# A change to a kernel

A Trainium2 kernel in raw Bass. Each change is traced through the code before it is run; then its result is given, and at the end why.

## The inputs

From the reference program:

~~~python
kernel_name = 'mk_lm_tower_d1_tok_ids768_r4_a3f2ce'
~~~

The reference program's inputs, by name, type and shape:

~~~text
x: int32 [8, 256]
L0_tok_emb: float32 [8000, 192]
L0_tok_Wq: float32 [64, 192]
L0_tok_bq: float32 [192]
L0_tok_Wk: float32 [64, 192]
L0_tok_bk: float32 [192]
L0_tok_Wv: float32 [64, 192]
L0_tok_bv: float32 [192]
L0_tok_Wf: float32 [192, 192]
L0_tok_bf: float32 [192]
L0_tok_g1: float32 [192]
L0_tok_b1: float32 [192]
L0_tok_g2: float32 [192]
L0_tok_b2: float32 [192]
L0_attn_Wq: float32 [192, 192]
L0_attn_Wk: float32 [192, 192]
L0_attn_Wv: float32 [192, 192]
L0_attn_Wo: float32 [192, 192]
L0_attn_proj: float32 [64, 16]
L0_ffn_ln1_g: float32 [192]
L0_ffn_ln1_b: float32 [192]
L0_ffn_qkv_w: float32 [192, 576]
L0_ffn_qkv_b: float32 [576]
L0_ffn_proj_w: float32 [192, 192]
L0_ffn_proj_b: float32 [192]
L0_ffn_ln2_g: float32 [192]
L0_ffn_ln2_b: float32 [192]
L0_ffn_gate_w: float32 [192, 8]
L0_ffn_w1: float32 [8, 192, 768]
L0_ffn_b1: float32 [8, 768]
L0_ffn_w2: float32 [8, 768, 192]
L0_ffn_b2: float32 [8, 192]
~~~

## The kernel

This version passes the check below. Parts that the changes do not touch are left out, as marked.

~~~python
from contextlib import ExitStack
import numpy as np
import concourse.bass as bass
from concourse import mybir
F32 = mybir.dt.float32
BF16 = mybir.dt.bfloat16
I32 = mybir.dt.int32
ALU = mybir.AluOpType
ACT = mybir.ActivationFunctionType
AX = mybir.AxisListType.X
B, S, D, V = 8, 256, 192, 8000
T = B * S
H, HD = 12, 16
G, J = 3, 4
DC = D // 3
C1 = D - 128
M = 64
E, HID = 8, 768
HT = HID // 128
NT = T // 128
QT_ = S // 128
CH = 512
NCH = T // CH
TK = 2
TILES = TK * NT + E - 1
UN = 6
TURNS = (TILES - TILES % UN) // UN
ROW = D + 2
LAYERS = 2
LAYER_LINKS = 90
STEPS = B * G
BN_EPS, LN_EPS, RF_EPS = 1e-5, 1e-5, 1e-4
class Chain:
    def __init__(self, eng, sem):
        self.eng, self.sem, self.base, self.k = eng, sem, 0, 0
    def put(self, ins):
        ins.then_inc(self.sem, 1)
        self.k += 1
    def wait(self):
        self.eng.wait_ge(self.sem, self.base + self.k)
    def link(self, ins):
        self.put(ins)
        self.wait()
    def enter(self, i, per):
        saved = self.base, self.k
        self.base, self.k = i * per + self.base + self.k, 0
        return saved, per
    def leave(self, mark, turns):
        (base, k), per = mark
        assert self.k == per, (self.k, per)
        self.base, self.k = base, k + turns * per
def build(nc, a, out):
    with ExitStack() as ctx:
        def sb(name, shape, dt=F32):
            return ctx.enter_context(nc.sbuf_tensor(name, shape, dt))
        def sem(name):
            return ctx.enter_context(nc.semaphore(name))
        PS = ctx.enter_context(nc.psum_tensor("PS", [128, 8, CH], F32))
# ... lines 59 to 63 left out
        upper = sb("upper", [128, 128])
        ones = sb("ones", [128, 128])
        token_no = sb("token_no", [128, NT], I32)
        marks = sb("marks", [128, NT + TILES])
# ... lines 68 to 121 left out
        def carve(n, dt=F32):
            flat = w2_s[:].rearrange("p e t d -> p (e t d)")[:, carved[0]:carved[0] + n]
            carved[0] += n
            assert carved[0] <= E * HT * D
            return flat if dt == F32 else flat.bitcast(dt)
        QT = carve(3 * S).rearrange("p (k q) -> p k q", k=3)
        QTb = carve(S, BF16).rearrange("p (k q) -> p k q", k=2)
        KM = carve(3 * J * S).rearrange("p (k j q) -> p k j q", k=3, j=J)
        KMb = carve(J * S, BF16).rearrange("p (k j q) -> p k j q", k=2, j=J)
        VA = carve(2 * QT_ * G * J * 32).rearrange("p (k t g j d) -> p k t g j d", k=2, t=QT_, g=G, j=J)
        rmax = carve(QT_ * J * 16, BF16).rearrange("p (t j d) -> p t j d", t=QT_, j=J)
        FW = QT_ * H * M
        early = w1_1_all[:].rearrange("p e n -> p (e n)")
        P = early[:, 0:8 * QT_ * S].rearrange("p (n j t q) -> p n j t q", n=4, j=2, t=QT_)
        KP, QP = (early[:, n * FW:(n + 1) * FW].rearrange("p (t h m) -> p t h m", t=QT_, h=H) for n in range(2))
        QPT = early[:, 2 * FW:3 * FW].rearrange("p (q t n) -> p q t n", t=QT_, n=128)
        QK = early[:, 3 * FW:4 * FW].rearrange("p (g k q) -> p g k q", g=G, k=2)
        av, rsum, on = (early[:, 4 * FW - (n + 1) * S:4 * FW - n * S] for n in range(3))
# ... lines 140 to 143 left out
        HB = sb("HB", [128, 2 * HT * CH])
# ... lines 145 to 148 left out
        SQ = carve(G * 2 * S).rearrange("p (g k q) -> p g k q", g=G, k=2)
        VB = carve(QT_ * D).rearrange("p (t d) -> p t d", t=QT_)
# ... lines 151 to 154 left out
        CTX = carve(2 * H * HD).rearrange("p (n h d) -> p n h d", h=2, d=HD)
# ... lines 156 to 159 left out
        CT = HB[:, 6 * S:6 * S + 384]
# ... lines 161 to 164 left out
        def area(t, at, *dims):
            n = int(np.prod(dims))
            names = " ".join(f"d{k}" for k in range(len(dims)))
            return t[:, at:at + n].rearrange(f"p ({names}) -> p {names}", **{f"d{k}": v for k, v in enumerate(dims)})
        XR = area(HB, 0, NT, ROW)
        RUN = NT * ROW
# ... lines 171 to 180 left out
        XT = area(xT0, 2 * HID, 2, 2, 128)
        XL = area(HB, RUN + 2 * HID, UN, ROW)
        HD_ = area(nT0, 0, 2, HT, 128)
        YS = area(nT0, 2 * HID, 2, D)
        B1S = sb("B1S", [128, 2, HT])
        slots_d = nc.dram_tensor("slots_d", (TILES * 128, ROW), F32).ap()
        sums_d = nc.dram_tensor("sums_d", (T + 128, D), F32).ap()
        names = """idx_in const_in tok_in weights_in moe_in pad_done out_done
            idx_ready dve_set pool_set pool_turn dve_step emb_sum emb_ps emb_ev h_ready
            in_ready proj_ps v_ps qkv_ev v_ev cast_done smax_ps smax_red mT_ps aug_done st_ps p_ready av_ps av_ev regrouped o_done
            bn_var bn_root bn1_done ffn_ps lnm_ps ln_cent ln_sq lnv_ps ln_root ln_inv ln_all ln_norm ln_aff
            rf_v rf_vev rf_qk rf_qkev rf_diag rf_dgT_ev rf_dgT rf_diagev rf_dd rf_fmax rf_stT rf_std rf_stb rf_stbev
# ... lines 193 to 201 left out
        consts = [(ident, a["c_ident"]), (head_half, a["c_head_half"]),
                  (pos, a["c_pos"].rearrange("(t p) d -> p t d", p=128)), (expert_no, a["c_expert_no"]),
                  (upper, a["c_upper"]), (ones, a["c_ones"]), (token_no, a["c_token_no"]), (marks, a["c_marks"]),
                  (quarter, a["c_quarter"]), (regroup, a["c_regroup"])]
        pads = []
        def by_head(w):
            return w.rearrange("c (g j d) -> c g j d", g=G, j=J)
# ... lines 209 to 219 left out
        def bias_cols(t, v):
            return [(t[32 * j:32 * j + HD, :], v.rearrange("(g j d) -> j d g", g=G, j=J)[j]) for j in range(J)]
# ... lines 222 to 225 left out
        def row(v):
            return v.rearrange("(a d) -> a d", a=1)
        def cols(t, k, v):
            return [(t[:, k, 0:1], v[0:128].rearrange("(p a) -> p a", a=1)),
                    (t[0:C1, k, 1:2], v[128:D].rearrange("(p a) -> p a", a=1))]
# ... lines 231 to 250 left out
        TOK_ZEROED = 3
        DVE_SETS = len(zeroed) + 2
        MEMSETS = 9
        TOK_IN = 16 * (len(tok_plain) + len(tok_heads))
        WEIGHTS_IN = 16 * (len(plain) + len(heads))
        @block.sync
        def _(sp):
# ... lines 258 to 260 left out
            sp.dma_start(tok_kb[:], a["c_kones"]).then_inc(s["pad_done"], 16)
            sp.dma_start(ff_kb[:], a["c_kones"]).then_inc(s["pad_done"], 16)
            for dst, src in tok_plain:
                sp.dma_start(dst, src).then_inc(s["tok_in"], 16)
            sp.wait_ge(s["pad_done"], 32)
            sp.wait_ge(s["dve_set"], TOK_ZEROED)
            for dst, src in tok_heads:
                sp.dma_start(dst, src).then_inc(s["tok_in"], 16)
            for dst, src in plain:
                sp.dma_start(dst, src).then_inc(s["weights_in"], 16)
            sp.wait_ge(s["dve_set"], len(zeroed))
            for dst, src in heads:
                sp.dma_start(dst, src).then_inc(s["weights_in"], 16)
            for dst, src in moe:
                sp.dma_start(dst, src).then_inc(s["moe_in"], 16)
            sp.dma_start(slots_d.rearrange("(n p) c -> p n c", p=128),
                         a["c_empty"][:, None, :].broadcast_to([128, TILES, ROW])).then_inc(s["fill_done"], 16)
            sp.dma_start(sums_d[T:], a["c_empty"][:, 0:D]).then_inc(s["fill_done"], 16)
            sp.wait_ge(s["o_done"], (LAYERS + 1) * STEPS)
            for dst, src in late:
                sp.dma_start(dst, src).then_inc(s["moe_in"], 16)
            sp.wait_ge(s["sum_ev"], NT)
            sp.dma_start(sums_d[0:T].rearrange("(t p) d -> p t d", p=128), rows[:]).then_inc(s["sums_in"], 16)
            sp.wait_ge(s["fill_done"], 32)
            sp.wait_ge(s["scatter_a"], 16 * NT)
            sp.wait_ge(s["scatter_b"], 16 * NT)
            def load(n, c):
                sp.dma_start(XL[:, c, :], slots_d[bass.ds(n * 128, 128), :]).then_inc(tile_in[c], 16)
            for c in range(UN):
                load(c, c)
            with sp.Fori(0, TURNS - 1) as i:
                for c in range(UN):
                    sp.wait_ge(s["y_free"], i * UN + (c + 3))
                    load(i * UN + (c + UN), c)
            for n in range(UN * TURNS, TILES):
                sp.wait_ge(s["y_free"], n - UN + 3)
                load(n, n % UN)
            sp.wait_ge(s["y_added"], 16 * TILES)
            sp.dma_start(out.rearrange("b s d -> (b s) d"), sums_d[0:T]).then_inc(s["out_done"], 16)
            sp.wait_ge(s["out_done"], 16)
        @block.gpsimd
        def _(pool):
            sets = ((mean_w[:], 1.0 / D), (ones12[:], 1.0), (eps_t[:], BN_EPS), (VA, 1.0), (rmax, 0.0), (CTX, 0.0),
                    (KM, 0.0), (bn_g[64:, :, 1:2], 0.0), (bn_b[64:, :, 1:2], 0.0))
            assert len(sets) == MEMSETS
            for k, (t, v) in enumerate(sets):
                if k == MEMSETS - 3:
                    pool.wait_ge(s["idx_ready"], 1)
                    for n in range(NT):
                        pool.indirect_dma_start(rows[:, n, :], None, a["L0_tok_emb"],
                                                bass.IndirectOffsetOnAxis(ap=idx_a[:, n:n + 1], axis=0))\
                            .then_inc(rows_in[n // QT_], 16)
                if k:
                    pool.wait_ge(s["pool_set"], k)
                nc.gpsimd.memset(t, v).then_inc(s["pool_set"], 1)
            pool.wait_ge(s["pool_set"], MEMSETS)
            def then(value, name):
                pool.wait_ge(s[name], value)
                pool.sem_inc(s["pool_turn"], 1)
            def copy_in(src0, src1, b, slot):
                cols = bass.ds(b * S, S)
                nc.gpsimd.tensor_copy(in0[:, slot, :], src0[:, cols]).then_inc(s["in_ready"], 1)
                nc.gpsimd.tensor_copy(in1[:, slot, :], src1[:, cols]).then_inc(s["in_ready"], 1)
            def attention(src0, src1, s0):
                def turn(c, i):
                    then(5 * s0 + 30 * i + (5 * c + 1), "qkv_ev")
                    nc.gpsimd.tensor_copy(QTb[:, c % 2, :], QT[:, c % 3, :]).then_inc(s["cast_done"], 1)
                    then(5 * s0 + 30 * i + (5 * c + 5), "qkv_ev")
                    nc.gpsimd.tensor_copy(KMb[:, c % 2], KM[:, c % 3]).then_inc(s["cast_done"], 1)
                    if c % G == 0 and c // G + 1 < B:
                        copy_in(src0, src1, 2 * i + c // G + 1, (c // G + 1) % 2)
                for c in range(3):
                    turn(c, 0)
                with pool.Fori(0, 3) as i:
                    for c in range(3, 9):
                        turn(c, i)
                for c in range(21, STEPS):
                    turn(c, 0)
            with pool.Fori(0, LAYERS) as l:
                then(l * (2 * NCH) + 2 * NCH, "h_ready")
                attention(hT0, hT1, l * STEPS)
            pool.wait_ge(s["ln_norm"], 2 * NCH)
            pool.sem_inc(s["rf_done"], 1)
            def rf_add(b):
                for k, (x, n) in enumerate(((hT0, 128), (hT1, C1))):
                    dst = x[0:n, bass.ds(b * S, S)]
                    nc.gpsimd.tensor_tensor(dst, dst, yT[0:n, S * k:S * k + S], ALU.add).then_inc(s["rf_done"], 1)
            copy_in(nT0, nT1, 0, 0)
            pool.wait_ge(s["rf_v"], 1)
            copy_in(nT0, nT1, 1, 0)
            with pool.Fori(0, B - 2) as b:
                then(b + 2, "rf_v")
                copy_in(nT0, nT1, b + 2, 0)
                then(b * 2 + 3, "rf_yev")
                rf_add(b)
            for b in (B - 2, B - 1):
                pool.wait_ge(s["rf_yev"], b * 2 + 3)
                rf_add(b)
            pool.wait_ge(s["ln_aff"], 2 * NCH)
            attention(nT0, nT1, LAYERS * STEPS)
            pool.wait_ge(s["fill_done"], 32)
            pool.wait_ge(s["slots_done"], 1)
            for k in range(TK):
                pool.wait_ge(s["meta_done"], k + 1)
                for t in range(NT):
                    if k == 0:
                        pool.wait_ge(s["xr_ev"], t + 1)
                    pool.indirect_dma_start(slots_d, bass.IndirectOffsetOnAxis(ap=slot[:, k, t:t + 1], axis=0),
                                            XR[:, t, :], None).then_inc(s["scatter_b" if k else "scatter_a"], 16)
            pool.wait_ge(s["sums_in"], 16)
            def add_tile(n, c):
                then(n + 3, "y_scaled")
                pool.indirect_dma_start(sums_d, bass.IndirectOffsetOnAxis(ap=XL[:, c, D:D + 1].bitcast(I32), axis=0),
                                        YS[:, c % 2, :], None, compute_op=ALU.add).then_inc(s["y_added"], 16)
                pool.wait_ge(s["y_added"], n * 16 + 16)
                pool.sem_inc(s["y_free"], 1)
            pool.sem_inc(s["y_free"], 2)
            with pool.Fori(0, TURNS) as i:
                for c in range(UN):
                    add_tile(i * UN + c, c)
            for n in range(UN * TURNS, TILES):
                add_tile(n, n % UN)
        @block.tensor
        def _(pe):
            pe.sem_inc(s["y_ps"], 2)
            pe.wait_ge(s["const_in"], 16 * len(consts))
            for b in range(B):
                pe.wait_ge(s["emb_sum"], b + 1)
                if b >= 4:
                    pe.wait_ge(s["emb_ev"], 2 * (b - 3))
                for t in range(QT_):
                    pe.transpose(PS[:, 2 * (b % 4), 128 * t:128 * t + 128], rows[:, QT_ * b + t, 0:128], ident[:])
                    last = pe.transpose(PS[0:C1, 2 * (b % 4) + 1, 128 * t:128 * t + 128], rows[:, QT_ * b + t, 128:D],
                                        ident[:])
                last.then_inc(s["emb_ps"], 1)
            def proj(c, step, wq, wk, batch2):
                g, pb = c % G, (c // G) % 2
                if c % G == 0:
                    pe.wait_ge(s["in_ready"], batch2)
                if c > 0:
                    pe.wait_ge(s["qkv_ev"], 5 * step)
                ins = (in0[:, pb, :], in1[:, pb, :])
                for w, lo in ((wq, 0), (wk, S)):
                    for n, (wt, ch) in enumerate(w):
                        last = pe.matmul(PS[:, 6, lo:lo + S], wt[:, g].rearrange("c j d -> c (j d)"),
                                  ins[ch][0:wt.shape[0]], start=n == 0, stop=n == len(w) - 1)
                last.then_inc(s["proj_ps"], 1)
            def proj_v(c, step, wv):
                pb = (c // G) % 2
                ins = (in0[:, pb, :], in1[:, pb, :])
                if c > 0:
                    pe.wait_ge(s["smax_red"], 4 * step)
                for t in range(QT_):
                    for n, (wt, ch) in enumerate(wv):
                        last = pe.matmul(PS[:, 5, D * t:D * t + D], ins[ch][0:wt.shape[0], 128 * t:128 * t + 128],
                                         wt[:], start=n == 0, stop=n == len(wv) - 1)
                last.then_inc(s["v_ps"], 1)
            def smax(c, step, batch, half):
                p = c % 2
                if half == 0:
                    pe.wait_ge(s["cast_done"], 2 * (step + 1))
                for j in (2 * half, 2 * half + 1):
                    if j == 0 and c > 0:
                        pe.wait_ge(s["aug_done"], step)
                    if j == 1 and c % G == 0:
                        pe.wait_ge(s["v_ev"], batch)
                    if j >= 2:
                        pe.wait_ge(s["smax_red"], 4 * step + j - 1)
                    for t in range(QT_):
                        last = pe.matmul(PS[:, 4 + j % 2, S * t:S * t + S],
                                         QTb[:, p, 128 * t:128 * t + 128], KMb[:, p, j, :], start=True, stop=True)
                    last.then_inc(s["smax_ps"], 1)
            def turn_max(c, step):
                pe.wait_ge(s["smax_red"], 4 * (step + 1))
                for t in range(QT_):
                    last = pe.transpose(PS[:, 4, :].bitcast(BF16)[:, 128 * t:128 * t + 128],
                                        rmax[:, t].rearrange("p j d -> p (j d)"), ident_b[:])
                last.then_inc(s["mT_ps"], 1)
            def scores(c, step, h):
                if c > 0:
                    pe.wait_ge(s["p_ready"], 2 * step + h - 1)
                if h == 0:
                    pe.wait_ge(s["aug_done"], step + 1)
                for t in range(QT_):
                    for j in (2 * h, 2 * h + 1):
                        last = pe.matmul(PS[:, j, S * t:S * t + S], KM[:, c % 3, j, 128 * t:128 * t + 128],
                                         QT[:, c % 3, :], start=True, stop=True)
                last.then_inc(s["st_ps"], 1)
            def weigh(c, step, batch):
                if c > 0:
                    pe.wait_ge(s["o_done"], step)
                pe.wait_ge(s["p_ready"], 2 * (step + 1))
                pe.wait_ge(s["v_ev"], batch)
                for t in range(QT_):
                    for j in range(J):
                        last = pe.matmul(PS[32 * j:32 * j + 32, 7, 0:S], VA[:, (c // G) % 2, t, c % G, j, :],
                                         P[:, 2 * (c % 2) + j // 2, j % 2, t, :], start=t == 0, stop=t == QT_ - 1,
                                         skip_group_check=True)
                last.then_inc(s["av_ps"], 1)
            def group(step):
                pe.wait_ge(s["av_ev"], step + 1)
                pe.matmul(PS[:, 7, S:2 * S], regroup, av, start=True, stop=True).then_inc(s["regrouped"], 1)
            def attention(s0, b0, v0, wq, wk, wv):
                def pj(c, i):
                    proj(c, s0 + 6 * i + c, wq, wk, 2 * (b0 + 2 * i + c // G + 1))
                def turn(c, i):
                    step = s0 + 6 * i + c
                    n1, w1 = (c + 1, step + 1, v0 + 2 * i + ((c + 1) // G + 1)), (c - 1, step - 1, v0 + 2 * i + ((c - 1) // G + 1))
                    scores(c, step, 0)
                    if c + 1 < STEPS:
                        smax(*n1, 0)
                    if c + 2 < STEPS:
                        pj(c + 2, i)
                    scores(c, step, 1)
                    if c + 1 < STEPS:
                        smax(*n1, 1)
                    if c > 0:
                        weigh(*w1)
                    if c + 1 < STEPS:
                        turn_max(c + 1, step + 1)
                    if c > 0:
                        group(step - 1)
                    if c + 2 < STEPS and (c + 2) % G == 0:
                        proj_v(c + 2, step + 2, wv)
                pj(0, 0)
                proj_v(0, s0, wv)
                pj(1, 0)
                smax(0, s0, v0 + 1, 0)
                smax(0, s0, v0 + 1, 1)
                turn_max(0, s0)
                for c in range(3):
                    turn(c, 0)
                with pe.Fori(0, 3) as i:
                    for c in range(3, 9):
                        turn(c, i)
                for c in range(21, STEPS):
                    turn(c, 0)
                weigh(STEPS - 1, s0 + STEPS - 1, v0 + B)
                group(s0 + STEPS - 1)
            def linear(w0, w1, x0, x1, done, ready=None):
                for c in range(NCH):
                    cs = slice(CH * c, CH * c + CH)
                    if ready:
                        pe.wait_ge(s[ready[0]], ready[1] + 2 * (c + 1))
                    for k, (lo, n) in enumerate(((0, 128), (128, C1))):
                        pe.matmul(PS[0:n, 2 * c + k, :], w0[:, lo:lo + n], x0[:, cs], start=True, stop=False)
                        pe.matmul(PS[0:n, 2 * c + k, :], w1[:, lo:lo + n], x1[:, cs], start=False, stop=True)\
                          .then_inc(s[done], 1)
            def layer_norm(x0, x1, n, src_ready=None):
                def spread(c):
                    pe.wait_ge(s["ln_inv"], n * NCH + c + 1)
                    for q in range(4):
                        last = pe.matmul(PS[:, 4 + c, 128 * q:128 * q + 128], quarter[:, q], rstd[:, c, :], start=True, stop=True)
                    last.then_inc(s["ln_all"], 1)
                def means(c):
                    cs = slice(CH * c, CH * c + CH)
                    if src_ready:
                        name, at, per = src_ready
                        pe.wait_ge(s[name], at + per * c)
                    pe.matmul(PS[:, c, :], mean_w[:], x0[:, cs], start=True, stop=False)
                    pe.matmul(PS[:, c, :], mean_w[0:C1, :], x1[0:C1, cs], start=False, stop=True).then_inc(s["lnm_ps"], 1)
                def variances(c):
                    pe.wait_ge(s["ln_sq"], 2 * (n * NCH + c + 1))
                    for k, rows_k in enumerate((128, C1)):
                        for q in range(4):
                            last = pe.matmul(PS[32 * q:32 * q + 32, 4 + c, 0:128], mean_w[0:rows_k, 0:32],
                                             sq[0:rows_k, c % 2, k, 128 * q:128 * q + 128], start=k == 0, stop=k == 1,
                                             skip_group_check=True)
                    last.then_inc(s["lnv_ps"], 1)
                means(0)
                means(1)
                means(2)
                variances(0)
                means(3)
                variances(1)
                spread(0)
                variances(2)
                spread(1)
                variances(3)
                spread(2)
                spread(3)
            pe.wait_ge(s["tok_in"], TOK_IN)
            pe.wait_ge(s["dve_set"], DVE_SETS)
            pe.wait_ge(s["pool_set"], MEMSETS)
            with pe.Fori(0, LAYERS) as l:
                attention(l * STEPS, l * B, l * B, [(tok_wq, 0)], [(tok_wk, 0)], [(tok_wv, 1)])
                linear(tok_wf0, tok_wf1, hT0, hT1, "ffn_ps", ("bn1_done", l * (2 * NCH)))
            pe.wait_ge(s["weights_in"], WEIGHTS_IN)
            layer_norm(hT0, hT1, 0, ("h_ready", LAYERS * 2 * NCH + 2, 2))
            IN0 = 2 * B * LAYERS
            PAIRS = H // 2
            def rf_proj_qk(b, g, bank):
                for k, (wa, wb) in enumerate(((rf_wq0, rf_wq1), (rf_wk0, rf_wk1))):
                    pe.matmul(PS[:, bank, S * k:S * k + S], wa[:, g].rearrange("c j d -> c (j d)"), in0[:, 0, :],
                              start=True, stop=False)
                    last = pe.matmul(PS[:, bank, S * k:S * k + S], wb[:, g].rearrange("c j d -> c (j d)"),
                                     in1[0:C1, 0, :], start=False, stop=True)
                last.then_inc(s["rf_qk"], 1)
            def rf_values():
                for t in range(QT_):
                    ts = slice(128 * t, 128 * t + 128)
                    pe.matmul(PS[:, 7, D * t:D * t + D], in0[:, 0, ts], rf_wv0[:], start=True, stop=False)
                    last = pe.matmul(PS[:, 7, D * t:D * t + D], in1[0:C1, 0, ts], rf_wv1[:], start=False, stop=True)
                last.then_inc(s["rf_v"], 1)
            def rf_squares():
                for g in range(G):
                    last = pe.matmul(PS[32 * g:32 * g + 32, 6, :], head_half[:], SQ[:, g].rearrange("p k q -> p (k q)"),
                                     start=True, stop=True, skip_group_check=True)
                last.then_inc(s["rf_diag"], 1)
            def rf_turn_squares(b):
                pe.wait_ge(s["rf_dgT_ev"], b + 1)
                for n in range(2 * QT_):
                    last = pe.transpose(PS[:, 4, 96 * n:96 * n + 96], diagT[:, 128 * n:128 * n + 128], ident[0:96, 0:96])
                last.then_inc(s["rf_dgT"], 1)
            def rf_features(k):
                for t in range(QT_):
                    for g in range(G):
                        blk = G * t + g
                        last = pe.matmul(PS[:, 3 * (1 - k) + blk // 2, S * (blk % 2):S * (blk % 2) + S],
                                         QK[:, g, k, 128 * t:128 * t + 128], rf_proj[:].rearrange("p j m -> p (j m)"),
                                         start=True, stop=True)
                last.then_inc(s["rf_dd"], 1)
            def rf_turn(b, more):
# ... lines 584 to 601 left out
                for blk in range(2 * PAIRS // 4):
                    for t, k in [(t, k) for t in range(QT_) for k in range(4)]:
                        n, p, r = 4 * blk + k, (4 * blk + k) % PAIRS, 32 * k
                        last = pe.matmul(PS[r:r + 32, 6, 128 * blk:128 * blk + 128],
                                         VB[:, t, 32 * p:32 * p + 32] if n < PAIRS else ones[:, 0:32],
                                         KP[:, t, 2 * p:2 * p + 2, :].rearrange("p h m -> p (h m)"),
                                         start=t == 0, stop=t == QT_ - 1, skip_group_check=True)
# ... lines 609 to 661 left out
            pe.wait_ge(s["ln_aff"], 2 * NCH)
            attention(LAYERS * STEPS, B * LAYERS + B, B * LAYERS, [(ff_wq0, 0), (ff_wq1, 1)], [(ff_wk0, 0), (ff_wk1, 1)],
                      [(ff_wv0, 0), (ff_wv1, 1)])
            pe.wait_ge(s["o_done"], (LAYERS + 1) * STEPS)
            linear(ff_wp0, ff_wp1, oT0, oT1, "xp_ps")
            layer_norm(xT0, xT1, 3, ("x2_done", 2, 2))
# ... lines 668 to 677 left out
            def turn_x(t):
                if t >= 2:
                    pe.wait_ge(s["xr_ev"], t - 1)
                pe.transpose(PS[:, 5 + t % 2, 0:128], nT0[:, 128 * t:128 * t + 128], ident[:])
                pe.transpose(PS[:, 5 + t % 2, 128:D], nT1[0:C1, 128 * t:128 * t + 128], ident[0:C1, 0:C1])\
                  .then_inc(s["xr_ps"], 1)
# ... lines 684 to 687 left out
            pe.matmul(PS[:, 7, 0:NT * E], upper[:], picks, start=True, stop=True)
            pe.matmul(PS[:, 7, NT * E:2 * NT * E], ones[:], picks, start=True, stop=True).then_inc(s["count_ps"], 1)
            for t in range(NT // 2, NT):
                turn_x(t)
# ... lines 692 to 707 left out
            def turn_tile(n, c, i):
                pe.wait_ge(tile_in[c % UN], i * 16 + 16 * (c // UN + 1))
                pe.wait_ge(s["xt_ev"], n * 2 + 2)
                x = XL[:, c % UN, :]
                pe.transpose(PS[:, 4 + c % 2, 0:128], x[:, 0:128], ident[:])
                pe.transpose(PS[0:C1, 4 + c % 2, 128:256], x[:, 128:D], ident[:]).then_inc(s["xt_ps"], 1)
            def up(n, c):
                pe.wait_ge(s["w1_in"], n * 3 + 3)
                pe.wait_ge(s["xt_ev"], n * 2 + 6)
                pe.wait_ge(s["hid_ready"], n * HT + HT)
                for m in range(HT):
                    o = PS[:, 2 * (c % 2) + m // 3, 128 * (m % 3):128 * (m % 3) + 128]
                    w = W1S[c % 2]
                    pe.matmul(o, w[:, 0, 128 * m:128 * m + 128], XT[:, c % 2, 0], start=True, stop=False)
                    last = pe.matmul(o, w[0:C1, 1, 128 * m:128 * m + 128], XT[0:C1, c % 2, 1], start=False, stop=True)
                    if m % 3 == 2:
                        last.then_inc(s["l1_ps"], 1)
            def down(n, c):
                e = pe.value_load(tile_e[0:1, bass.ds(n, 1)], min_val=0, max_val=E - 1)
                pe.wait_ge(s["hid_ready"], n * HT + 3 * HT)
                pe.wait_ge(s["y_scaled"], n + 1)
                for m in range(HT):
                    last = pe.matmul(PS[:, 6 + c % 2, 0:D], HD_[:, c % 2, m], w2_s[:, bass.ds(e, 1), m, :],
                                     start=m == 0, stop=m == HT - 1)
                last.then_inc(s["y_ps"], 1)
            pe.wait_ge(s["tile_e_done"], 1)
            pe.wait_ge(s["sum_ev"], NT)
            turn_tile(0, 0, 0)
            up(0, 0)
            turn_tile(1, 1, 0)
            def step(n, c, i):
                if not (isinstance(n, int) and n + 1 >= TILES):
                    up(n + 1, c + 1)
                if not (isinstance(n, int) and n + 2 >= TILES):
                    turn_tile(n + 2, c + 2, i)
                down(n, c)
            with pe.Fori(0, TURNS) as i:
                for c in range(UN):
                    step(i * UN + c, c, i)
            for n in range(UN * TURNS, TILES):
                step(n, n % UN, TURNS)
        @block.scalar
        def _(act):
            act.sem_inc(s["hid_ready"], 2 * HT)
            act.sem_inc(s["rf_yev"], 1)
            act.sem_inc(s["xt_ev"], 4)
            act.sem_inc(s["y_scaled"], 2)
            act.wait_ge(s["dve_set"], DVE_SETS)
            for b in range(B):
                act.wait_ge(s["emb_ps"], b + 1)
                nc.scalar.copy(hT0[:, S * b:S * b + S], PS[:, 2 * (b % 4), 0:S]).then_inc(s["emb_ev"], 1)
                nc.scalar.copy(hT1[0:C1, S * b:S * b + S], PS[0:C1, 2 * (b % 4) + 1, 0:S]).then_inc(s["emb_ev"], 1)
            def exps(c, step, h, scale):
                act.wait_ge(s["st_ps"], 2 * step + (h + 1))
                nc.scalar.activation(P[:, 2 * (c % 2) + h].rearrange("p j t q -> p (j t q)"),
                                     PS[:, 2 * h:2 * h + 2, :].rearrange("p b q -> p (b q)"), ACT.Exp,
                                     scale=scale).then_inc(s["p_ready"], 1)
            def queries(c, step, func, qb):
                act.wait_ge(s["proj_ps"], step + 1)
                nc.scalar.activation(QT[:, c % 3, :], PS[:, 6, 0:S], func, bias=qb[:, c % G:c % G + 1]).then_inc(s["qkv_ev"], 1)
            def keys(c, func, kb):
                for j in range(J):
                    r = slice(32 * j, 32 * j + 32)
                    nc.scalar.activation(KM[r, c % 3, j, :], PS[r, 6, S:2 * S], func, bias=kb[r, c % G:c % G + 1])\
                      .then_inc(s["qkv_ev"], 1)
            def batch_values(c, batch, func):
                act.wait_ge(s["v_ps"], batch)
                v = VA[:, (c // G) % 2].rearrange("p t g j d -> p (t g j) d")
                nc.scalar.activation(v[:, :, 0:HD], PS[:, 5, 0:QT_ * D].rearrange("p (n d) -> p n d", d=HD), func)\
                  .then_inc(s["v_ev"], 1)
            def values(step):
                act.wait_ge(s["av_ps"], step + 1)
                nc.scalar.copy(av, PS[:, 7, 0:S]).then_inc(s["av_ev"], 1)
            def attention(s0, v0, func, qb, kb, scale):
                def turn(c, i):
                    step = s0 + 6 * i + c
                    exps(c, step, 0, scale)
                    if c + 2 < STEPS:
                        queries(c + 2, step + 2, func, qb)
                        keys(c + 2, func, kb)
                    exps(c, step, 1, scale)
                    if c > 0:
                        values(step - 1)
                    if c + 2 < STEPS and (c + 2) % G == 0:
                        batch_values(c + 2, v0 + 2 * i + ((c + 2) // G + 1), func)
                queries(0, s0, func, qb)
                keys(0, func, kb)
                batch_values(0, v0 + 1, func)
                queries(1, s0 + 1, func, qb)
                keys(1, func, kb)
                for c in range(3):
                    turn(c, 0)
                with act.Fori(0, 3) as i:
                    for c in range(3, 9):
                        turn(c, i)
                for c in range(21, STEPS):
                    turn(c, 0)
                values(s0 + STEPS - 1)
            def layer_norm(y0, y1, n, aff=None):
                for c in range(NCH):
                    cs = slice(CH * c, CH * c + CH)
                    act.wait_ge(s["ln_cent"], 2 * (n * NCH + c + 1))
                    if c >= 2:
                        act.wait_ge(s["lnv_ps"], n * NCH + c - 1)
                    nc.scalar.activation(sq[:, c % 2, 0, :], y0[:, cs], ACT.Square).then_inc(s["ln_sq"], 1)
                    nc.scalar.activation(sq[0:C1, c % 2, 1, :], y1[0:C1, cs], ACT.Square).then_inc(s["ln_sq"], 1)
                for c in range(NCH):
                    act.wait_ge(s["lnv_ps"], n * NCH + c + 1)
                    nc.scalar.activation(rstd[:, c, :], PS[:, 4 + c, 0:128], ACT.Sqrt, bias=eps_t[:, 0:1])\
                      .then_inc(s["ln_root"], 1)
                if aff is not None:
                    for c in range(NCH):
                        cs = slice(CH * c, CH * c + CH)
                        act.wait_ge(s["ln_norm"], 2 * (n * NCH + c + 1))
                        nc.scalar.activation(y0[:, cs], y0[:, cs], ACT.Identity, bias=ln_b[:, aff, 0:1],
                                             scale=ln_g[:, aff, 0:1]).then_inc(s["ln_aff"], 1)
                        nc.scalar.activation(y1[0:C1, cs], y1[0:C1, cs], ACT.Identity, bias=ln_b[0:C1, aff, 1:2],
                                             scale=ln_g[0:C1, aff, 1:2]).then_inc(s["ln_aff"], 1)
            act.wait_ge(s["tok_in"], TOK_IN)
            act.wait_ge(s["pool_set"], MEMSETS)
            with act.Fori(0, LAYERS) as l:
                attention(l * STEPS, l * B, ACT.Relu, tok_qb, tok_kb, float(D) ** -0.5)
                for n in range(2):
                    act.wait_ge(s["bn_var"], l * 4 + 2 * (n + 1))
                    nc.scalar.activation(bn_s[:, 2, :], mv[:, :, 1], ACT.Sqrt, bias=eps_t[:, 0:1])\
                      .then_inc(s["bn_root"], 1)
            act.wait_ge(s["weights_in"], WEIGHTS_IN)
            layer_norm(nT0, nT1, 0)
            def rf_qk(b, g, bank):
                act.wait_ge(s["rf_qk"], b * G + (g + 1))
                for dst, func in ((QK, ACT.Copy), (SQ, ACT.Square)):
                    nc.scalar.activation(dst[:, g].rearrange("p k q -> p (k q)"), PS[:, bank, :], func,
                                         scale=float(HD) ** -0.25).then_inc(s["rf_qkev"], 1)
            def rf_values(b):
                act.wait_ge(s["rf_v"], b + 1)
                nc.scalar.copy(VB, PS[:, 7, 0:QT_ * D].rearrange("p (t d) -> p t d", t=QT_)).then_inc(s["rf_vev"], 1)
            def rf_squares(b):
                act.wait_ge(s["rf_diag"], b + 1)
                nc.scalar.copy(diagT, PS[0:32 * G, 6, :]).then_inc(s["rf_dgT_ev"], 1)
            def rf_exp(b, k, X):
                act.wait_ge(s["rf_sub"], b * 2 + (k + 1))
                v = X.rearrange("p t h m -> p (t h m)")
                nc.scalar.activation(v, v, ACT.Exp).then_inc(s["rf_exp"], 1)
            def rf_turn(b, more):
                if more:
                    rf_qk(b + 1, 0, 7)
                rf_exp(b, 0, KP)
                if more:
                    rf_qk(b + 1, 1, 6)
                    rf_qk(b + 1, 2, 7)
                rf_exp(b, 1, QP)
                act.wait_ge(s["rf_ctT"], b + 1)
                nc.scalar.copy(CT, PS[:, 6, 0:384]).then_inc(s["rf_ctTev"], 1)
                if more:
                    rf_values(b + 1)
# ... lines 863 to 885 left out
            layer_norm(nT0, nT1, 2, 0)
            attention(LAYERS * STEPS, LAYERS * B, ACT.Identity, ff_qb, ff_kb, float(HD) ** -0.5)
            layer_norm(nT0, nT1, 3, 1)
            for c in range(NCH):
                act.wait_ge(s["lg_ps"], c + 1)
                nc.scalar.copy(lgT[:, CH * c:CH * c + CH], PS[0:E, c, :]).then_inc(s["lg_ev"], 1)
            def turned_x(t):
                act.wait_ge(s["xr_ps"], t + 1)
                nc.scalar.copy(XR[:, t, 0:D], PS[:, 5 + t % 2, 0:D]).then_inc(s["xr_ev"], 1)
# ... lines 895 to 907 left out
            def turned(n, c):
                act.wait_ge(s["xt_ps"], n + 1)
                nc.scalar.copy(XT[:, c % 2, 0], PS[:, 4 + c % 2, 0:128]).then_inc(s["xt_ev"], 1)
                nc.scalar.copy(XT[0:C1, c % 2, 1], PS[0:C1, 4 + c % 2, 128:256]).then_inc(s["xt_ev"], 1)
            def hidden(n, c):
                for m in range(HT):
                    if m % 3 == 0:
                        act.wait_ge(s["l1_ps"], n * 2 + (m // 3 + 1))
                    if m == 0:
                        act.wait_ge(s["y_ps"], n + 1)
                    nc.scalar.activation(HD_[:, c % 2, m], PS[:, 2 * (c % 2) + m // 3, 128 * (m % 3):128 * (m % 3) + 128],
                                         ACT.Gelu, bias=B1S[:, c % 2, m:m + 1]).then_inc(s["hid_ready"], 1)
            def scaled(n, c):
                act.wait_ge(s["y_ps"], n + 3)
                act.wait_ge(s["y_free"], n + 1)
                nc.scalar.activation(YS[:, c % 2], PS[:, 6 + c % 2, 0:D], ACT.Copy, scale=XL[:, c % UN, D + 1:D + 2])\
                  .then_inc(s["y_scaled"], 1)
# ... lines 925 to 928 left out
            def step(n, c):
                if not (isinstance(n, int) and n + 1 >= TILES):
                    hidden(n + 1, c + 1)
                if not (isinstance(n, int) and n + 2 >= TILES):
                    turned(n + 2, c + 2)
                scaled(n, c)
# ... lines 935 to 940 left out
        def _(dve):
# ... lines 942 to 945 left out
            dve.wait_ge(s["idx_in"], 16)
            ch.link(ts_(idx_b[:], tok_idx[:], 0, V, ALU.is_lt, ALU.mult))
            ch.link(tt(idx_b[:], idx_b[:], tok_idx[:], ALU.add))
            ts_(idx_a[:], idx_b[:], 0, V - 1, ALU.max, ALU.min).then_inc(s["idx_ready"], 1)
            for t in zeroed[TOK_ZEROED:]:
                nc.vector.memset(t[:], 0.0).then_inc(s["dve_set"], 1)
# ... lines 952 to 964 left out
            def maxima(c, step):
                for j in range(J):
                    dve.wait_ge(s["smax_ps"], 4 * step + (j + 1))
                    nc.vector.tensor_reduce(rmax[:, :, j, HD], PS[:, 4 + j % 2, :].rearrange("p (t k) -> p t k", t=QT_),
                                            AX, ALU.max).then_inc(s["smax_red"], 1)
                dve.wait_ge(s["mT_ps"], step + 1)
                tt(QT[:, c % 3, :], QT[:, c % 3, :], PS[:, 4, :].bitcast(BF16)[:, 0:S], ALU.subtract).then_inc(s["aug_done"], 1)
            def normalise(c, step, b, add):
                g = c % G
                lo, cols = 64 * (g % 2), bass.ds(b * S, S)
                rs = slice(lo, lo + 64)
                dve.wait_ge(s["regrouped"], step + 1)
                ch.link(nc.vector.reciprocal(rsum[0:64, :], PS[64:128, 7, S:2 * S]))
                if add:
                    dst = (hT0, hT1)[g // 2][rs, cols]
                    ch.link(tt(on[rs, :], PS[0:64, 7, S:2 * S], rsum[0:64, :], ALU.mult))
                    tt(dst, dst, on[rs, :], ALU.add).then_inc(s["o_done"], 1)
                else:
                    tt((oT0, oT1)[g // 2][rs, cols], PS[0:64, 7, S:2 * S], rsum[0:64, :], ALU.mult).then_inc(s["o_done"], 1)
            def attention(s0, add, src0, src1):
                def turn(c, i):
                    step = s0 + 6 * i + c
                    if c + 1 < STEPS:
                        maxima(c + 1, step + 1)
                    if c > 0:
                        normalise(c - 1, step - 1, 2 * i + (c - 1) // G, add)
                    if add and c > G and c % G == 1:
                        b = 2 * i + (c // G - 1)
                        dve.wait_ge(s["o_done"], step - 1)
                        part_stats(bass.ds(b, 1), bass.ds(b * S, S))
                nc.vector.tensor_copy(in0[:, 0, :], src0[:, 0:S]).then_inc(s["in_ready"], 1)
                nc.vector.tensor_copy(in1[:, 0, :], src1[:, 0:S]).then_inc(s["in_ready"], 1)
                maxima(0, s0)
                for c in range(3):
                    turn(c, 0)
                per = 16 if add else 6
                with dve.Fori(0, 3) as i:
                    mark = ch.enter(i, per)
                    for c in range(3, 9):
                        turn(c, i)
                    ch.leave(mark, 3)
                for c in range(21, STEPS):
                    turn(c, 0)
                normalise(STEPS - 1, s0 + STEPS - 1, B - 1, add)
            def part_stats(k, cs):
                ch.put(nc.vector.bn_stats(stats[:, 0, k, :], hT0[:, cs]))
                ch.put(nc.vector.bn_stats(stats[0:C1, 1, k, :], hT1[0:C1, cs]))
            def batch_norm(n, parts, done, roots):
# ... lines 1013 to 1018 left out
                ch.link(nc.vector.reciprocal(part, part))
                ch.link(tt(scale, part, bn_g[:, n, :], ALU.mult))
                ch.link(tt(part, mv[:, :, 0], scale, ALU.mult))
                ch.link(tt(shift, bn_b[:, n, :], part, ALU.subtract))
                for c in range(NCH):
                    for k, (x, rows_k) in enumerate(((hT0, 128), (hT1, C1))):
                        v = x[0:rows_k, CH * c:CH * c + CH]
                        ts_(v, v, bn_s[0:rows_k, 0, k:k + 1], bn_s[0:rows_k, 1, k:k + 1], ALU.mult, ALU.add)\
                            .then_inc(s[done], 1)
            def layer_norm(x0, x1, y0, y1, n):
# ... lines 1029 to 1033 left out
                def invert(c):
                    dve.wait_ge(s["ln_root"], n * NCH + c + 1)
                    nc.vector.reciprocal(rstd[:, c, :], rstd[:, c, :]).then_inc(s["ln_inv"], 1)
                invert(0)
                for c in range(NCH):
# ... lines 1039 to 1041 left out
                    dve.wait_ge(s["ln_all"], n * NCH + c + 1)
                    tt(y0[:, cs], y0[:, cs], PS[:, 4 + c, :], ALU.mult).then_inc(s["ln_norm"], 1)
                    tt(y1[0:C1, cs], y1[0:C1, cs], PS[0:C1, 4 + c, :], ALU.mult).then_inc(s["ln_norm"], 1)
            dve.wait_ge(s["tok_in"], TOK_IN)
            dve.wait_ge(s["pool_set"], MEMSETS)
            with dve.Fori(0, LAYERS) as l:
                mark = ch.enter(l, LAYER_LINKS)
                dve.wait_ge(s["h_ready"], l * (2 * NCH) + 2)
                attention(l * STEPS, True, hT0, hT1)
                dve.wait_ge(s["o_done"], l * STEPS + STEPS)
                part_stats(B - 1, slice(S * (B - 1), T))
                batch_norm(0, B, "bn1_done", l * 2 + 1)
# ... lines 1054 to 1067 left out
            def wide(v):
                return v[:, :, None].broadcast_to([128, QT_ * H, M])
            def rf_squares(b):
                dve.wait_ge(s["rf_dgT"], b + 1)
                nc.vector.tensor_copy(fsub[:].rearrange("p k t (g j) -> p (k t) g j", j=J),
                                      PS[:, 4, 0:384].rearrange("p (n g r) -> p n g r", g=G, r=32)[:, :, :, 0:J])\
                    .then_inc(s["rf_diagev"], 1)
            def rf_key_maxima(b):
                dve.wait_ge(s["rf_dd"], b * 2 + 1)
                nc.vector.tensor_reduce(flat[1], dd[1], AX, ALU.max).then_inc(s["rf_fmax"], 1)
            def rf_turn(b, more):
                dve.wait_ge(s["rf_stT"], b + 1)
                ch.link(nc.vector.tensor_reduce(stab[:], PS[0:H, 6, 0:S], AX, ALU.max))
                ts_(stab_d[:], ident[0:H, 0:H], stab[:, 0:1], None, ALU.mult).then_inc(s["rf_std"], 1)
                dve.wait_ge(s["rf_stb"], b + 1)
                tt(fsub[:, 1], fsub[:, 1], PS[:, 6, 256:256 + H][:, None, :].broadcast_to([128, QT_, H]), ALU.add)\
                    .then_inc(s["rf_stbev"], 1)
                dve.wait_ge(s["rf_stbev"], b + 1)
                def subtract(k, X):
                    tt(X.rearrange("p t h m -> p (t h) m"), dd[k], wide(sub[k]), ALU.subtract).then_inc(s["rf_sub"], 1)
                def add_eps(n, X):
                    dve.wait_ge(s["rf_exp"], b * 2 + (n + 1))
                    v = X.rearrange("p t h m -> p (t h m)")
                    ts_(v, v, RF_EPS, None, ALU.add).then_inc(s["rf_eps"], 1)
                subtract(1, KP)
                dve.wait_ge(s["rf_dd"], b * 2 + 2)
                ch.link(nc.vector.tensor_reduce(flat[0], dd[0], AX, ALU.max))
                ch.link(tt(sub[0], flat[0], sub[0], ALU.add))
                add_eps(0, KP)
# ... lines 1097 to 1105 left out
                for o, n, cs in parts:
                    tt(o, PS[0:n, 7, cs], rden[0:n, cs], ALU.mult).then_inc(s["rf_o"], 1)
                if more:
                    rf_key_maxima(b + 1)
# ... lines 1110 to 1120 left out
            dve.wait_ge(s["ln_aff"], 2)
            attention(LAYERS * STEPS, False, nT0, nT1)
            for c in range(NCH):
                cs = slice(CH * c, CH * c + CH)
# ... lines 1125 to 1131 left out
            def by_token(v):
                return v[:, :, None].broadcast_to([128, NT, E])
            numbers = expert_no[:, None, :].broadcast_to([128, NT, E])
            dve.wait_ge(s["lgT_ps"], 1)
            ch.link(nc.vector.tensor_copy(lg.rearrange("p t e -> p (t e)"), PS[:, 4, 0:NT * E]))
            logits = lg
            for n in range(2):
                top, first, pick = gs[:, n, :], gs[:, 3, :], gt[:, 3 + n]
                ch.link(nc.vector.tensor_reduce(top, logits, AX, ALU.max))
                ch.link(tt(gt[:, 0], logits, by_token(top), ALU.is_equal))
                ch.link(stt(gt[:, 1], gt[:, 0], -float(2 * E), numbers, ALU.mult, ALU.add))
                ch.link(nc.vector.tensor_reduce(first, gt[:, 1], AX, ALU.min))
                ch.link(tt(pick, gt[:, 1], by_token(first), ALU.is_equal))
                if n == 0:
                    ch.link(stt(gt[:, 2], pick, -3e38, lg, ALU.mult, ALU.add))
                    logits = gt[:, 2]
            tt(gt[:, 2], gt[:, 3], gt[:, 4], ALU.add).then_inc(s["picks_done"], 1)
# ... lines 1149 to 1152 left out
            dve.wait_ge(s["gate_exp"], 1)
            ch.link(ts_(gs[:, 4, :], gs[:, 2, :], 1.0, None, ALU.add))
            ch.link(nc.vector.reciprocal(gs[:, 4, :], gs[:, 4, :]))
            ch.link(tt(gs[:, 5, :], gs[:, 2, :], gs[:, 4, :], ALU.mult))
            ch.link(tt(gt[:, 0], gt[:, 3], by_token(gs[:, 4, :]), ALU.mult))
            ch.link(tt(gt[:, 1], gt[:, 4], by_token(gs[:, 5, :]), ALU.mult))
            tt(gt[:, 5], gt[:, 0], gt[:, 1], ALU.add).then_inc(s["gates_done"], 1)
            dve.wait_ge(s["gates_done"], 1)
# ... lines 1161 to 1167 left out
            ch.link(tt(count[:], before[:, NT - 1, :], total[:, NT - 1, :], ALU.add))
            ch.link(tt(more, count[:, :, None].broadcast_to([128, E, NT]),
                       marks[:, None, 0:NT].broadcast_to([128, E, NT]), ALU.is_gt))
            ch.link(nc.vector.tensor_reduce(erun[:, 0, 9:9 + E], more, AX, ALU.add))
            for k in range(3):
                x, y = erun[:, k % 2, :], erun[:, (k + 1) % 2, :]
                ch.link(tt(y[:, 8:9 + E], x[:, 8:9 + E], x[:, 8 - 2 ** k:9 + E - 2 ** k], ALU.add))
            first, end = erun[:, 1, 8:8 + E], erun[:, 1, 9:9 + E]
            ch.link(stt(gt[:, 2], first[:, None, :].broadcast_to([128, NT, E]), 128.0, before, ALU.mult, ALU.add))
            ch.link(tt(gt[:, 2], gt[:, 2], inside, ALU.add))
            ch.link(tt(gt[:, 0:2], gt[:, 3:5], gt[:, 2:3].broadcast_to([128, TK, NT, E]), ALU.mult))
            ch.link(nc.vector.tensor_reduce(gs[:, 0:2, :], gt[:, 0:2], AX, ALU.add))
            nc.vector.tensor_copy(slot[:], gs[:, 0:2, :]).then_inc(s["slots_done"], 1)
            dve.wait_ge(s["lgT_ps"], 1)
            ch.link(nc.vector.tensor_copy(XR[:, :, D].bitcast(I32), token_no[:]))
            nc.vector.tensor_copy(XR[:, :, D + 1], gs[:, 4, :]).then_inc(s["meta_done"], 1)
            ch.link(tt(told, end[0:1, None, :].broadcast_to([1, TILES, E]),
                       marks[0:1, NT:, None].broadcast_to([1, TILES, E]), ALU.is_le))
            ch.link(nc.vector.tensor_reduce(tile_f[:], told, AX, ALU.add))
            ts_(tile_e[:], tile_f[:], float(E - 1), None, ALU.min).then_inc(s["tile_e_done"], 1)
            def stage(n, c):
                e = dve.value_load(tile_e[0:1, bass.ds(n, 1)], min_val=0, max_val=E - 1)
                if not isinstance(n, int) or n >= 2:
                    dve.wait_ge(s["l1_ps"], n * 2 - 2)
                w = W1S[c % 2]
                nc.vector.tensor_copy(w[:, 0], w1_0[:, bass.ds(e, 1), :].rearrange("p a n -> p (a n)")).then_inc(s["w1_in"], 1)
                nc.vector.tensor_copy(w[0:C1, 1], w1_1[:, bass.ds(e, 1), :].rearrange("p a n -> p (a n)")).then_inc(s["w1_in"], 1)
                if not isinstance(n, int) or n >= 2:
                    dve.wait_ge(s["hid_ready"], n * HT + HT)
                nc.vector.tensor_copy(B1S[:, c % 2], b1_s[:, bass.ds(e, 1), :].rearrange("p a n -> p (a n)")).then_inc(s["w1_in"], 1)
# ... lines 1198 to 1207 left out
def constants():
# ... lines 1209 to 1229 left out
    c["c_pos"] = pe
    c["c_upper"] = np.triu(np.ones((128, 128), np.float32), 1)
    c["c_ones"] = np.ones((128, 128), np.float32)
    c["c_token_no"] = np.arange(T, dtype=np.int32).reshape(NT, 128).T.copy()
    marks = np.concatenate([128 * np.arange(NT), np.arange(TILES)]).astype(np.float32)
    c["c_marks"] = np.tile(marks, (128, 1))
# ... lines 1236 to 1238 left out
    c["c_expert_no"] = np.tile(np.arange(E, dtype=np.float32), (128, 1))
    return c
def kernel(**inputs):
# ... lines 1242 to 1248 left out
    for name, v in given.items():
# ... lines 1250 to 1252 left out
        aps[name] = nc.dram_tensor(f"in_{name}", v.shape, mybir.dt.from_np(v.dtype), kind="ExternalInput").ap()
    out = nc.dram_tensor("out_0", (B, S, D), F32, kind="ExternalOutput").ap()
# ... lines 1255 to 1258 left out
~~~

## The check

Each version is built for the chip and then run in the instruction-level simulator with its race detector on. The run must end, and the outputs must be finite and agree with the reference within bounds. A version can fail by a data race, a semaphore race, a deadlock, NaN or inf, wrong values, a read of memory that it has not written, or a refusal by the build. The simulator fills memory that was never written with NaN and refuses most reads of bytes that still belong to an earlier tile.

## Change 1, to the kernel above

~~~diff
--- before.py
+++ after.py
@@ -326,7 +326,7 @@
                     then(5 * s0 + 30 * i + (5 * c + 1), "qkv_ev")
                     nc.gpsimd.tensor_copy(QTb[:, c % 2, :], QT[:, c % 3, :]).then_inc(s["cast_done"], 1)
                     then(5 * s0 + 30 * i + (5 * c + 5), "qkv_ev")
-                    nc.gpsimd.tensor_copy(KMb[:, c % 2], KM[:, c % 3]).then_inc(s["cast_done"], 1)
+                    nc.gpsimd.tensor_tensor(KMb[:, c % 2], KM[:, c % 3], KM[:, c % 3], op=ALU.max).then_inc(s["cast_done"], 1)
                     if c % G == 0 and c // G + 1 < B:
                         copy_in(src0, src1, 2 * i + c // G + 1, (c // G + 1) % 2)
                 for c in range(3):
@@ -469,13 +469,13 @@
                     scores(c, step, 0)
                     if c + 1 < STEPS:
                         smax(*n1, 0)
-                    if c + 2 < STEPS:
-                        pj(c + 2, i)
                     scores(c, step, 1)
                     if c + 1 < STEPS:
                         smax(*n1, 1)
                     if c > 0:
                         weigh(*w1)
+                    if c + 3 < STEPS:
+                        pj(c + 3, i)
                     if c + 1 < STEPS:
                         turn_max(c + 1, step + 1)
                     if c > 0:
@@ -485,6 +485,7 @@
                 pj(0, 0)
                 proj_v(0, s0, wv)
                 pj(1, 0)
+                pj(2, 0)
                 smax(0, s0, v0 + 1, 0)
                 smax(0, s0, v0 + 1, 1)
                 turn_max(0, s0)
@@ -782,19 +783,20 @@
                 def turn(c, i):
                     step = s0 + 6 * i + c
                     exps(c, step, 0, scale)
-                    if c + 2 < STEPS:
-                        queries(c + 2, step + 2, func, qb)
-                        keys(c + 2, func, kb)
                     exps(c, step, 1, scale)
                     if c > 0:
                         values(step - 1)
+                    if c + 3 < STEPS:
+                        queries(c + 3, step + 3, func, qb)
+                        keys(c + 3, func, kb)
                     if c + 2 < STEPS and (c + 2) % G == 0:
                         batch_values(c + 2, v0 + 2 * i + ((c + 2) // G + 1), func)
                 queries(0, s0, func, qb)
                 keys(0, func, kb)
                 batch_values(0, v0 + 1, func)
-                queries(1, s0 + 1, func, qb)
-                keys(1, func, kb)
+                for c in (1, 2):
+                    queries(c, s0 + c, func, qb)
+                    keys(c, func, kb)
                 for c in range(3):
                     turn(c, 0)
                 with act.Fori(0, 3) as i:
~~~

### Trace

1. The hunks, in order.
   - Pool: the cast into `KMb[:, c % 2]` becomes `tensor_tensor(KM, KM, op=ALU.max)`. It touches KM, KMb and `cast_done`.
   - PE `turn`: `pj(c + 2, i)` leaves its place between `smax(*n1, 0)` and `scores(c, step, 1)`. `pj(c + 3, i)` comes after `weigh`. It touches PS bank 6, in0/in1, `qkv_ev`, `proj_ps` and `in_ready`.
   - PE prologue: `pj(2, 0)` is added before `smax(0, ...)`.
   - ACT `turn`: `queries`/`keys` for c+2 leave the space between the two `exps`; those for c+3 come after `values(step - 1)`. They write QT and KM slot c % 3 and increment `qkv_ev`.
   - ACT prologue: `queries`/`keys` run for c = 1 and 2 before turn 0.

2. Pool operand. Both inputs are the same fp32 SBUF view, and the output is the bf16 SBUF view that the copy wrote. max(x, x) is x, then a cast. No PSUM is involved, and `rf_add` already issues `nc.gpsimd.tensor_tensor`. Two inputs take longer on this engine, which matters only for timing. `cast_done` still rises by 2 per turn, so `smax`'s `2 * (step + 1)` holds.

3. Coverage of the steps. G = 3 and STEPS = 24. The prologue projects 0, 1 and 2. Turns 0..2 give 3, 4, 5. The loop c = 3..8 with i = 0, 1, 2 gives 6..11, 12..17, 18..23. The tail c = 21..23 fails `c + 3 < STEPS`. Each of the 24 steps is projected once, and ACT matches turn for turn. `qkv_ev` ends at 5 * 24 per attention, as before.

4. Does the new order deadlock? In turn 0, `pj(3)` waits `in_ready` for batch 1. Pool gives it in its turn 0, after `qkv_ev` 5 * s0 + 5, which ACT's prologue supplies. In a middle turn, c = 6, `pj(9)` waits `qkv_ev` 5 * (s0 + 9): keys(8) ran in ACT turn 5. ACT turn 6 needs `values(5)`, whose `av_ps` comes from weigh(5), ahead of pj(9) on PE. In the last projecting turn, step 20, pj(23) waits for keys(22) of turn 19. In the prologue, pj(2) waits keys(1), and ACT's `batch_values(0)` before it needs `v_ps` from `proj_v(0)`, already issued. No cycle appears.

5. QT and KM have three slots, so queries(c+3) overwrites slot c % 3. Are the readers of step c finished? ACT's preceding `exps(c, step, 1)` waits `st_ps` 2 * step + 2, so both halves of scores(c) have completed. scores(c) itself followed `aug_done` step + 1, hence DVE's subtraction, hence turn_max and smax(c), hence both pool casts. All readers of that slot are behind the write.

6. in0/in1 have two slots. Pool's `copy_in` at c = 3k overwrites batch k-1. Pool has passed `qkv_ev` of step 3k, which follows pj(3k). The Trainium skill states that matmuls start and complete in program order, so pj(3k-1) and proj_v of batch k-1, issued earlier, have also read. For k = 1, pj(3) is issued after `proj_v(0)`. That hazard is covered.

7. Bank 6 is rewritten by pj(c+3) only after `qkv_ev` 5 * (step + 3), when queries and keys of c+2 have read it. For the prologue, pj(2) waits 5 * (s0 + 2), reached after keys(1). Bank 7, used by weigh and group, keeps its `o_done` and `regrouped` waits. Bank 5 keeps `smax_red` in proj_v and `v_ev` in smax.

8. QTb and KMb have only two slots: `QTb[:, c % 2, :]` and `KMb[:, c % 2]`. What keeps pool's cast of step c from overwriting operands that smax(c-2) still reads? Pool's only wait before the write is `then(5 * s0 + 30 * i + (5 * c + 1), "qkv_ev")`, with 5 * c + 5 for the keys. There is no direct wait on `smax_ps` or `smax_red`, so the protection is whatever `queries(c)` waited on.

9. In the old code, queries(2) stood in ACT turn 0 after `exps(0, step, 0)`, which waits `st_ps`. That needs scores(0, 0), which waits `aug_done`, which needs turn_max(0) after all of smax(0). The removed position therefore carried this edge.

10. The new steady state: queries(c) waits `proj_ps` from pj(c), issued in PE turn c-3 after `smax(*n1, 1)` of step c-2. For c = 3, pj(3) follows smax(1, half 1), which reads slot 1. For c = 9 it follows smax(7), also slot 1. For c = 23, smax(21). Matmul completion order gives the edge, so turns from c = 3 on are safe.

11. The prologue, c = 2. PE order is `pj(0, 0)`, `proj_v(0, s0, wv)`, `pj(1, 0)`, `pj(2, 0)`, then the two halves of smax(0). ACT's queries(2) waits `proj_ps` s0 + 3, which pj(2) supplies before smax(0) is issued. ACT then takes `qkv_ev` to 5 * s0 + 15 without any wait on smax(0): its prologue waits are `proj_ps` 1, `v_ps`, `proj_ps` 2 and `proj_ps` 3.

12. Pool through its first turns: turn 0 casts into slot 0 and does `copy_in`; turn 1 casts into slot 1. Turn 2 waits `qkv_ev` 5 * s0 + 11 and writes `QTb[:, 0, :]`, then waits 5 * s0 + 15 and writes `KMb[:, 0]`. None of these waits depends on smax(0).

13. smax(0) reads `QTb[:, 0, ...]` and `KMb[:, 0, j, :]` for j = 0..3. It waits `cast_done` 2 * (s0 + 1), so it follows the first cast. For j = 2 and 3 it also waits for DVE's `smax_red` 4 * s0 + 1 and + 2, so these reads may come late. Does some edge run from these reads to pool's turn 2? DVE's `smax_red` goes back to PE only. Pool waits neither for it nor for `aug_done` in this span. The pair is unordered in all three attentions, for QTb and KMb alike. If the write comes first, step 0 takes its maxima from step 2's queries and keys. The Trainium skill describes engines as synchronised only through semaphores, so nothing implicit closes this.

14. Left-out lines declare `w2_s`, which QTb is carved from, and hold parts of DVE's prologue, but pool's waits and ACT's prologue are printed in full. The finding rests on those. No deadlock, illegal operand or unset read was found beside it. Wrong maxima could alter rounding, but the unordered access comes first, and it exists on every schedule. The forecast is a data race between pool's step 2 casts into slot 0 and PE's smax(0) reads.

Verdict before the run: it fails with a data race (chance of passing: 4 in 100).

### Result

The version was refused by the build.

~~~text
AssertionError: tensor_tensor on nc.gpsimd: max with in0 dt.float32, in1 dt.float32 and out dt.bfloat16 has no Pool-engine datapath: with a floating-point out the Pool engine runs only pow, or add, subtract and mult on floating-point inputs (neuron-cc: NCC_IBIR766 "the Pool engine only supports pow/add/subtract/mult for float TensorTensor", or NCC_IXCG966 / NCC_IXCG083 when in0 is a 32- or 64-bit integer); use nc.vector.tensor_tensor
  line 301, in build: @block.gpsimd
  line 341, in _: attention(hT0, hT1, l * STEPS)
  line 333, in attention: turn(c, 0)
  line 329, in turn: nc.gpsimd.tensor_tensor(KMb[:, c % 2], KM[:, c % 3], KM[:, c % 3], op=ALU.max).then_inc(s["cast_done"], 1)
~~~

## Trying a fix

The build refuses Pool's `tensor_tensor` of `ALU.max`: float32 `in0` and `in1`, bfloat16 `out`. For floating-point output the message allows only pow, or add, subtract and mult on floating-point inputs. Change 1 put max into the `KMb` cast; step 2 judged the values, not the opcode. `rf_add` uses the allowed `ALU.add`, so no other printed Pool line slips. A repair needs a legal cast without changed values; `tensor_copy` supplies it, and QTb is already cast so. Moving the cast to Vector would alter that engine's order. The refusal hides steps 11 to 13: `pj(2, 0)` releases step 2's casts before smax(0) has read slot 0. Placing it after both halves of smax(0) gives the prologue the steady state's edge and keeps the three-step lookahead.

~~~diff
--- before.py
+++ after.py
@@ -327,5 +327,5 @@
                     nc.gpsimd.tensor_copy(QTb[:, c % 2, :], QT[:, c % 3, :]).then_inc(s["cast_done"], 1)
                     then(5 * s0 + 30 * i + (5 * c + 5), "qkv_ev")
-                    nc.gpsimd.tensor_tensor(KMb[:, c % 2], KM[:, c % 3], KM[:, c % 3], op=ALU.max).then_inc(s["cast_done"], 1)
+                    nc.gpsimd.tensor_copy(KMb[:, c % 2], KM[:, c % 3]).then_inc(s["cast_done"], 1)
                     if c % G == 0 and c // G + 1 < B:
                         copy_in(src0, src1, 2 * i + c // G + 1, (c // G + 1) % 2)
@@ -486,7 +486,7 @@
                 proj_v(0, s0, wv)
                 pj(1, 0)
-                pj(2, 0)
                 smax(0, s0, v0 + 1, 0)
                 smax(0, s0, v0 + 1, 1)
+                pj(2, 0)
                 turn_max(0, s0)
                 for c in range(3):
~~~

The copy is legal on Pool and leaves `cast_done` at two per step. With `pj(2, 0)` behind smax(0), queries(2) and both step 2 casts follow the slot 0 reads. The new risk is a prologue deadlock, but smax(0) needs only keys(0), the casts of step 0, `batch_values(0)` and DVE's maxima, none of which waits for pj(2). Projection counts stay the same. A remaining risk is an ordering that rests on left-out lines. Chance of passing: 88 in 100.

The patched version passed the check.

The patch cures the refusal, and its run, with the race detector on, reports no race; the patched version was not run on a chip. It gives up the two-input Pool cast and, in the prologue, the issue of `pj(2, 0)` ahead of smax(0). The three-step lookahead stays. The two edits ran together, so the run does not prove that the move was needed; that rests on the printed waits.

## Why change 1 failed

The deciding rule comes from the message: Pool's floating-point `tensor_tensor` has a short list of operations, and max is not on it. The build therefore stops in `block.gpsimd` before anything is simulated. Before the change, `nc.gpsimd.tensor_copy` stood in that place and needed no such operation.

The order of the casts has no part in the refusal. Its rule is that Pool may rewrite slot 0 of QTb and KMb only behind an edge from the reads of smax(0). In the patched version that edge runs through `proj_ps`, which `pj(2, 0)` raises after both halves of smax(0).

On a chip. The build refuses this version, so no program exists and nothing reaches a chip.

The trace in hindsight. Step 2 went wrong. It took "`rf_add` already issues `nc.gpsimd.tensor_tensor`" as enough, but that line uses `ALU.add`, and no Pool line printed in the passing kernel uses `ALU.max`. The operation and dtypes were not tested as a combination.

Step 14 therefore missed the illegal operation. Its "the unordered access comes first" and its forecast of a data race are false, because the refusal by the build precedes any run.

The race traced in steps 11 to 13 follows from the printed waits, but no run showed it: the failing version was never simulated, and the patched version has the edge.

To carry over. When a change puts a `tensor_tensor` on Pool, check the ALU operation together with the input and output dtypes against what Pool supports; another Pool `tensor_tensor` with a different operation does not show that this one is legal.
